# A change to a kernel

A Trainium2 kernel in raw Bass. Each change is traced through the code before it is run; then its result is given, and at the end why.

## The inputs

From the reference program:

~~~python
kernel_name = 'mk_conv_attn_hybrid_d4_conv_nhwc1024_r4_eb88f5'
~~~

The reference program's inputs, by name, type and shape:

~~~text
x: float32 [8, 16, 32, 256]
L0_conv_Wt: float32 [128, 256]
L0_conv_Wp: float32 [128, 256]
L0_conv_Wg: float32 [128, 256]
L0_conv_Ww: float32 [256, 128]
L0_conv_gamma: float32 [256]
L0_conv_beta: float32 [256]
L1_conv_Wt: float32 [128, 256]
L1_conv_Wp: float32 [128, 256]
L1_conv_Wg: float32 [128, 256]
L1_conv_Ww: float32 [256, 128]
L1_conv_gamma: float32 [256]
L1_conv_beta: float32 [256]
L2_attn_W_qkv: float32 [256, 384]
L2_attn_W_o: float32 [256, 256]
L2_ffn_proj_w: float32 [8, 256]
L2_ffn_proj_b: float32 [8]
L2_ffn_expert_bias: float32 [8]
L2_ffn_fc1_w: float32 [8, 512, 256]
L2_ffn_fc1_b: float32 [8, 512]
L2_ffn_fc2_w: float32 [8, 256, 512]
L2_ffn_fc2_b: float32 [8, 256]
L2_ffn_sh1_w: float32 [1024, 256]
L2_ffn_sh1_b: float32 [1024]
L2_ffn_sh2_w: float32 [256, 1024]
L2_ffn_sh2_b: float32 [256]
L3_attn_Wq: float32 [256, 256]
L3_attn_Wk: float32 [64, 256]
L3_attn_Wv: float32 [64, 256]
L3_attn_Wo: float32 [256, 256]
L3_attn_Wkc: float32 [4, 16]
L3_attn_Wg_slc: float32 [16, 256]
L3_attn_Wg_swa: float32 [16, 256]
L3_ffn_w1: float32 [8, 256, 1024]
L3_ffn_b1: float32 [8, 1024]
L3_ffn_w2: float32 [8, 1024, 256]
L3_ffn_b2: float32 [8, 256]
L3_ffn_gate_w: float32 [256, 8]
L3_ffn_gate_b: float32 [8]
L3_ffn_expert_biases: float32 [8]
~~~

## The kernel

This version passes the check below. Parts that the changes do not touch are left out, as marked.

~~~python
from contextlib import ExitStack
import numpy as np
import concourse.bass as bass
from concourse import mybir
F32 = mybir.dt.float32
F32R = mybir.dt.float32r
BF16 = mybir.dt.bfloat16
I32 = mybir.dt.int32
U32 = mybir.dt.uint32
ALU = mybir.AluOpType
ACT = mybir.ActivationFunctionType
AX = mybir.AxisListType
ds = bass.ds
P = 128
B, T, N, C = 8, 16, 32, 256
LAT = C // 2
S = T * N
TOK = B * S
KC = C // P
NT = TOK // P
TB = S // P
NH, NKV, HD = 16, 4, 16
GR = NH // NKV
# ... lines 24 to 28 left out
ROWS3 = 2 * P
SLOT_TILES = {2: E * ROOM, 3: EXPERT_TILES * ROWS3 // P}
DUMMY_ROWS = {2: ROOM * P, 3: 2 * P}
# ... lines 32 to 42 stand in the diff
    emb = np.concatenate([freqs, freqs], axis=-1)
    width_of = (np.arange(P) % 32 // GR, np.arange(P) % (HD // 2))
# ... lines 45 to 51 stand in the diff
        "c_expert": np.ascontiguousarray(np.broadcast_to(np.arange(E, dtype=np.float32), (P, E))),
        "c_tilestart": np.ascontiguousarray(np.broadcast_to(
            np.arange(EXPERT_TILES, dtype=np.float32) * ROWS3, (P, EXPERT_TILES))),
        "c_dummy2": (TOK + np.arange(P)[:, None] + np.arange(SLOT_TILES[2])[None, :] % ROOM * P).astype(np.float32),
        "c_dummy3": (TOK + np.arange(P)[:, None] + np.arange(SLOT_TILES[3])[None, :] % 2 * P).astype(np.float32),
        "c_bits": np.ascontiguousarray(np.broadcast_to(
# ... lines 58 to 69 left out
class Net:
    def __init__(self, nc, ctx, dram):
        self.nc, self.ctx, self.dram = nc, ctx, dram
        self.part, self.sems = 0, []
# ... lines 74 to 76 left out
        self.stats = self.sb("x_stats", [P, NT, 6], F32)
        self.xT = None
    def hold_channels(self, tag, ctx):
        self.xT = self.sb(f"{tag}_x_channels", [P, KC, TOK], F32, ctx)
    def go_on(self, engine):
        engine.sem_inc(self.going, 1)
    def sb(self, name, shape, dt, ctx=None):
        return (ctx or self.ctx).enter_context(self.nc.sbuf_tensor(name, shape, dt))
    def ps(self, name, shape, dt, ctx):
        return ctx.enter_context(self.nc.psum_tensor(name, shape, dt))
    def sem(self, name):
        semaphore = self.nc.alloc_semaphore(name=name)
        self.sems.append(semaphore)
        return semaphore
    def clear_semaphores(self):
# ... lines 92 to 95 left out
        self.going = self.sem(f"going{self.part}")
class Ahead:
    def __init__(self, net, name, ctx):
        self.net, self.name, self.ctx, self.pairs = net, name, ctx, []
        self.loaded = net.sem(f"{name}_loaded")
    def tile(self, name, shape, source=None, dt=F32):
        tile = self.net.sb(f"{self.name}_{name}", shape, dt, self.ctx)
        if source is not None:
            self.load(tile[:], source)
        return tile
# ... lines 106 to 110 left out
    def wait(self, engine):
        engine.wait_ge(self.loaded, 16 * len(self.pairs))
def load_tokens(net, ahead):
    nc = net.nc
    with ExitStack() as ctx:
        ring = [net.sb(f"load_ring{p}", [P, TB, C], F32, ctx) for p in range(2)]
        turned = net.ps("load_turned", [P, 2, KC, S], F32, ctx)
# ... lines 118 to 123 left out
        with nc.Block() as block:
            @block.sync
            def _(sp):
                sp.dma_start(net.ident[:, :], net.dram["c_ident"]).then_inc(const_in, 16)
                def load(b, p):
                    sp.dma_start(ring[p][:, :, :], x_tiles[:, ds(b * TB, TB), :]).then_inc(loaded[p], 16)
# ... lines 130 to 157 left out
            def _(act):
                with act.Fori(0, B // 2) as i:
                    for p in range(2):
                        act.wait_ge(turned_ready, i * 2 + p + 1)
                        act.activation(net.xT[:, 0, ds((i * 2 + p) * S, S)], turned[:, p, 0, :],
                                       ACT.Copy).then_inc(copied_a, 1)
            @block.vector
            def _(dve):
                with dve.Fori(0, B // 2) as i:
                    for p in range(2):
                        dve.wait_ge(turned_ready, i * 2 + p + 1)
                        dve.tensor_copy(net.xT[:, 1, ds((i * 2 + p) * S, S)],
                                        turned[:, p, 1, :]).then_inc(copied_v, 1)
# ... lines 171 to 183 left out
def token_stats(net, dve, b, done):
    for t in range(TB):
        dve.bn_stats(net.stats[:, ds(b * TB + t, 1), :], net.x[:, ds(b * TB + t, 1), :]).then_inc(done, 1)
def conv_weights(net, layer, ctx):
    ahead = Ahead(net, f"L{layer}_conv_weights", ctx)
    dram = net.dram
    ahead.w_in = ahead.tile("w_in", [P, 3, C])
# ... lines 191 to 197 stand in the diff
            ahead.load(ahead.affine[:, j, c:c + 1],
                       dram[f"L{layer}_conv_{w}"][c * P:(c + 1) * P].rearrange("(p a) -> p a", a=1))
    return ahead
# ... lines 201 to 246 stand in the diff
        sqrt_asked, sqrt_done = sem("sqrt_asked"), sem("sqrt_done")
        norm_step = sem("norm_step")
        norm_ready = sem("norm_ready")
        bn_done_a, bn_done_v = sem("bn_done_a"), sem("bn_done_v")
# ... lines 251 to 263 stand in the diff
                for j in range(3):
                    for k in range(KC):
                        bank, at = ((ps_s[:, 0, :], 2 * j + k) if 2 * j + k < 4 else (ps_s[:, 1, :], 2 * j + k - 4))
                        pe.transpose(bank[:, at * P:(at + 1) * P], w_in[:, j, k * P:(k + 1) * P], net.ident[:, :])
# ... lines 268 to 270 left out
                pe.wait_ge(w_ready, 2)
                def product(out, left, right, first=True, last=True):
                    (left_high, left_low), (right_high, right_low) = left, right
                    pe.matmul(out, left_low, right_high, start=first, stop=False)
                    pe.matmul(out, left_high, right_high, start=False, stop=False)
                    return pe.matmul(out, left_high, right_low, start=False, stop=last)
# ... lines 277 to 344 stand in the diff
                                                    normed[p][:, c, t * P:(t + 1) * P], net.ident[:, :])
                        last.then_inc(bn_turned, 1)
                    turn(0, 0, True)
                    turn(1, 1, True)
                    with pe.Fori(1, B // 2) as i:
                        for p in range(2):
# ... lines 351 to 393 stand in the diff
                if not to_tokens:
                    act.activation(net.xT[:, 0, :], net.xT[:, 0, :], ACT.Identity, bias=shift[:, 0:1],
                                   scale=scale[:, 0:1]).then_inc(bn_done_a, 1)
                else:
                    def norm0(b, p, first):
                        if not first:
                            act.wait_ge(bn_turned, b - 1)
                        act.activation(normed[p][:, 0, :], net.xT[:, 0, ds(b * S, S)], ACT.Identity,
# ... lines 402 to 408 stand in the diff
                    with act.Fori(1, B // 2) as i:
                        for p in range(2):
                            take(i * 2 + p - 2, p)
# ... lines 412 to 507 stand in the diff
                    s.did(dve.bn_aggr(mv[:, c, :], stats[:, c, :, :].rearrange("p b f -> p (b f)")))
                s.wait()
# ... lines 510 to 517 left out
                dve.tensor_tensor(shift, affine[:, 1, :], tmp, ALU.subtract).then_inc(norm_ready, 1)
                dve.wait_ge(norm_ready, 1)
                if not to_tokens:
                    dve.tensor_scalar(net.xT[:, 1, :], net.xT[:, 1, :], scale[:, 1:2], shift[:, 1:2],
                                      ALU.mult, ALU.add).then_inc(bn_done_v, 1)
                else:
                    def norm1(b, p, first):
                        if not first:
                            dve.wait_ge(bn_turned, b - 1)
                        dve.tensor_scalar(normed[p][:, 1, :], net.xT[:, 1, ds(b * S, S)], scale[:, 1:2], shift[:, 1:2],
                                          ALU.mult, ALU.add).then_inc(bn_done_v, 1)
# ... lines 529 to 542 left out
        first, second = conv_weights(net, 0, ctx), conv_weights(net, 1, ctx)
        load_tokens(net, first)
        conv_block(net, 0, False, first, ahead=second)
        conv_block(net, 1, True, second)
def layer_norm(net, tag, ahead, to_dram=None):
    nc = net.nc
    with ExitStack() as ctx:
        sb = lambda name, shape, dt=F32: net.sb(f"{tag}_{name}", shape, dt, ctx)
        sem = lambda name: net.sem(f"{tag}_{name}")
        mv = sb("mv", [P, NT, 2])
        var, root, rstd, tmp = (sb(n, [P, NT]) for n in ("var", "root", "rstd", "tmp"))
        normed = [sb(f"normed{p}", [P, TB, C]) for p in range(2)]
        turned = net.ps(f"{tag}_turned", [P, 2, KC, S], F32, ctx)
# ... lines 556 to 559 left out
        copied = sem("copied")
        stored = [sem(f"stored{p}") for p in range(2)]
        with nc.Block() as block:
            @block.vector
            def _(dve):
                for t in range(NT):
                    dve.bn_aggr(mv[:, t, :], net.stats[:, t, :]).then_inc(aggr_step, 1)
# ... lines 567 to 587 left out
            def _(pe):
                def turn(b, p, first):
                    pe.wait_ge(normed_ready, b + 1)
                    if not first:
                        pe.wait_ge(copied, b - 1)
# ... lines 593 to 603 left out
            def _(act):
                act.wait_ge(sqrt_asked, 1)
                act.activation(root[:, :], root[:, :], ACT.Sqrt).then_inc(sqrt_done, 1)
                with act.Fori(0, B // 2) as i:
                    for p in range(2):
                        act.wait_ge(turned_ready, i * 2 + p + 1)
                        act.activation(net.xT[:, :, ds((i * 2 + p) * S, S)], turned[:, p, :, :],
                                       ACT.Copy).then_inc(copied, 1)
# ... lines 612 to 624 left out
def qkv_weights(net, layer, ctx):
    ahead = Ahead(net, f"L{layer}_qkv_weights", ctx)
    dram = net.dram
    if layer == 2:
        ahead.plain = ahead.tile("plain", [P, KC, 3 * P], dram["L2_attn_W_qkv"].rearrange("(k p) n -> p k n", p=P))
    else:
        ahead.w_in = ahead.tile("w_in", [P, 3, C])
# ... lines 632 to 634 left out
        ahead.wg_in = ahead.tile("wg_in", [32, C])
        ahead.load(ahead.wg_in[0:16, :], dram["L3_attn_Wg_slc"])
        ahead.load(ahead.wg_in[16:32, :], dram["L3_attn_Wg_swa"])
        ahead.rope = ahead.tile("rope", [P, 4, S], dram["c_rope"])
    return ahead
def project_plain(net, weights, ahead, scratch, values):
    nc = net.nc
    tag = "L2_qkv"
    KV = NKV * HD
    PAIRS = B // 2
    with ExitStack() as ctx:
        sb = lambda name, shape, dt=F32: net.sb(f"{tag}_{name}", shape, dt, ctx)
        sem = lambda name: net.sem(f"{tag}_{name}")
# ... lines 648 to 657 left out
        w_ready = sem("w_ready")
        q_ready, q_high, q_rested, q_middle, q_low = (sem(f"q_{n}") for n in ("ready", "high", "rested", "middle", "low"))
        k_ready, k_high, k_rested, k_middle, k_low = (sem(f"k_{n}") for n in ("ready", "high", "rested", "middle", "low"))
# ... lines 661 to 663 left out
        with nc.Block() as block:
            @block.sync
            def _(sp):
# ... lines 667 to 673 left out
                def store_k(i):
                    sp.wait_ge(k_low, i + 1)
                    for u in range(2):
                        at = (2 * i + u) * KV
# ... lines 678 to 787 left out
def project_rotary(net, weights, ahead, scratch, values, gates):
    nc = net.nc
    tag = "L3_qkv"
    KV = NKV * HD
# ... lines 792 to 794 left out
    with ExitStack() as ctx:
        sb = lambda name, shape, dt=F32: net.sb(f"{tag}_{name}", shape, dt, ctx)
        sem = lambda name: net.sem(f"{tag}_{name}")
# ... lines 798 to 809 left out
        w_in, wg_in, rope = weights.w_in, weights.wg_in, weights.rope
        w_turned, w_ready = sem("w_turned"), sem("w_ready")
        ready, vg_ready, vg_copied, vg_turned = (sem(n) for n in ("ready", "vg_ready", "vg_copied", "vg_turned"))
        k_ready = sem("k_ready")
        cosines, sined, rotated, high, rested, middle, low = (
# ... lines 815 to 826 left out
        with nc.Block() as block:
            @block.sync
            def _(sp):
                ahead.start(sp)
                for n, o in enumerate(order):
                    sp.wait_ge(low, n + 1)
                    src = parts[n % 3]
                    if isinstance(o, str):
                        at = 4 * int(o[1]) * KV
# ... lines 836 to 931 left out
            def _(dve):
# ... lines 933 to 943 left out
                def rotate(n):
                    o = order[n]
                    at = 2 if isinstance(o, str) else 0
# ... lines 947 to 1005 left out
def attention(net, layer, weights, scratch, values, gates, out):
# ... lines 1007 to 1014 left out
    with ExitStack() as ctx:
        sb = lambda name, shape, dt=F32: net.sb(f"{tag}_{name}", shape, dt, ctx)
        sem = lambda name: net.sem(f"{tag}_{name}")
# ... lines 1018 to 1050 left out
        with nc.Block() as block:
# ... lines 1052 to 1113 left out
            def _(pe):
# ... lines 1115 to 1148 left out
                def weigh_values(u, j, kb, first):
# ... lines 1150 to 1155 left out
                    for r in range(GR):
                        src = {0: pr[:, r, :], 1: pr[:, GR + r, 0:3 * P],
# ... lines 1158 to 1229 left out
            def _(dve):
# ... lines 1231 to 1254 left out
                def split_tops(u, j, first):
# ... lines 1256 to 1258 left out
                    rows, src = top_rows[j % 2], ps_top[0:GR * TB, 0:P]
# ... lines 1260 to 1305 left out
    ahead = Ahead(net, f"L{layer}_out_weights", ctx)
    source = net.dram["L2_attn_W_o" if layer == 2 else "L3_attn_Wo"]
    ahead.w_in = ahead.tile("w_in", [P, KC, C], source.rearrange("(k p) c -> p k c", p=P))
    ahead.causal = ahead.tile("causal", [P, P], net.dram["c_causal"])
# ... lines 1310 to 1314 left out
        sb = lambda name, shape, dt=F32: net.sb(f"{tag}_{name}", shape, dt, ctx)
        sem = lambda name: net.sem(f"{tag}_{name}")
        w_in = weights.w_in
# ... lines 1318 to 1320 left out
        turned = net.ps(f"{tag}_turned", [P, KC, S], F32, ctx)
        w_ps = net.ps(f"{tag}_w_ps", [P, KC, C], F32, ctx)
        proj = [net.ps(f"{tag}_proj{p}", [P, TB, C], F32, ctx) for p in range(2)]
        w_turned, w_ready = sem("w_turned"), sem("w_ready")
        rows_ready = sem("rows_ready")
        turned_ready = sem("turned_ready")
        copied = sem("copied")
        projected = sem("projected")
        added = sem("added")
        stats_step = sem("stats_step")
# ... lines 1331 to 1350 left out
                def project(b, p, first):
                    pe.wait_ge(copied, b + 1)
                    if not first:
                        pe.wait_ge(added, b - 1)
                    for t in range(TB):
                        for k in range(KC):
                            last = pe.matmul(proj[p][:, t, :], rowsT[p][:, k, t * P:(t + 1) * P], w[:, k, :],
                                             start=k == 0, stop=k == KC - 1)
                    last.then_inc(projected, 1)
# ... lines 1360 to 1433 left out
    ahead = Ahead(net, f"L{layer}_route_constants", ctx)
    dram = net.dram
    ahead.room = ahead.tile("room", [P, C])
    if layer == 2:
        ahead.w_in = ahead.room[0:E, :]
        ahead.load(ahead.w_in, dram["L2_ffn_proj_w"])
        ahead.bits = ahead.tile("bits", [P, BITS, E], dram["c_bits"], I32)
        bias, expert_bias = dram["L2_ffn_proj_b"], dram["L2_ffn_expert_bias"]
    else:
        ahead.w_in = ahead.room[:, 0:KC * E].rearrange("p (k e) -> p k e", k=KC)
        ahead.load(ahead.w_in, dram["L3_ffn_gate_w"].rearrange("(k p) e -> p k e", p=P))
        bias, expert_bias = dram["L3_ffn_gate_b"], dram["L3_ffn_expert_biases"]
    ahead.bias_z = ahead.tile("bias_z", [P, E], bias.partition_broadcast(P))
    ahead.bias_row = ahead.tile("bias_row", [P, E], expert_bias.partition_broadcast(P))
    ahead.before = ahead.tile("before", [P, P], dram["c_before"])
    ahead.expert_no = ahead.tile("expert_no", [P, E], dram["c_expert"])
    if layer == 3:
        ahead.tile_start = ahead.tile("tile_start", [P, EXPERT_TILES], dram["c_tilestart"])
    ahead.dummy = ahead.tile("dummy", [P, SLOT_TILES[layer]], dram[f"c_dummy{layer}"])
    ahead.lane = ahead.tile("lane", [P, P], dram["c_lane"])
    return ahead
def route(net, layer, constants, tables, early_loads=(), shared=None):
# ... lines 1456 to 1459 left out
        sb = lambda name, shape, dt=F32: net.sb(f"{tag}_{name}", shape, dt, ctx)
        sem = lambda name: net.sem(f"{tag}_{name}")
# ... lines 1462 to 1480 left out
        w_in, bias_z, bias_row, before = constants.w_in, constants.bias_z, constants.bias_row, constants.before
        expert_no, lane, dummy = constants.expert_no, constants.lane, constants.dummy
        z, sig, key, first, second, chosen, tmp, weights = (
            late(n, by_tile) for n in ("z", "sig", "key", "first", "second", "chosen", "tmp", "weights"))
# ... lines 1485 to 1488 left out
        high, low = sb("high", [P, 2, NT]), sb("low", [P, 2, NT])
# ... lines 1490 to 1508 left out
        ps_out = net.ps(f"{tag}_ps_out", [P, 2, 2, S], F32, ctx)
# ... lines 1510 to 1515 left out
        w_turned, w_ready = sem("w_turned"), sem("w_ready")
# ... lines 1517 to 1531 left out
            def _(sp):
                for to, source in early_loads:
                    with nc.allow_non_contiguous_dma(reason="bias columns"):
                        sp.dma_start(to, source).then_inc(early_loaded, 16)
                if shared is not None:
                    shared.load(sp)
                if early_loads:
                    sp.wait_ge(early_loaded, len(early_loads) * 16)
# ... lines 1540 to 1612 left out
            def _(act):
                for h in range(2):
                    act.wait_ge(z_ready, h + 1)
                    act.activation(z_rows[h], ps_wide[:, h, :], ACT.Copy).then_inc(z_copied, 1)
                act.wait_ge(z_in, 1)
                act.activation(sig[:, :, :], z[:, :, :], ACT.Exp, scale=-1.0).then_inc(exp_done, 1)
                if shared is not None:
                    shared.activate(act)
# ... lines 1621 to 1890 left out
        self.net = net
        sb = lambda name, shape, dt=F32: net.sb(f"L2_shared_{name}", shape, dt, ctx)
        sem = lambda name: net.sem(f"L2_shared_{name}")
        def pair(name, shape):
            return tuple(sb(f"{name}_{part}", shape, F32R) for part in ("high", "low"))
# ... lines 1896 to 1904 left out
        self.full = [sb(f"full{j}", [P, S]) for j in range(self.RING)]
# ... lines 1906 to 1912 left out
        self.w_in = [sem(f"w_in{h}") for h in range(2)]
        self.turned, self.w_high, self.w_low = sem("turned"), sem("w_high"), sem("w_low")
# ... lines 1915 to 1922 left out
        dram, net = self.net.dram, self.net
# ... lines 1924 to 1928 left out
        with net.nc.allow_non_contiguous_dma(reason="bias columns"):
# ... lines 1930 to 1957 left out
    def product(self, pe, out, left, right, first, last):
        (left_high, left_low), (right_high, right_low) = left, right
        pe.matmul(out, left_low, right_high, start=first, stop=False)
        pe.matmul(out, left_high, right_high, start=False, stop=False)
        return pe.matmul(out, left_high, right_low, start=False, stop=last)
# ... lines 1963 to 1998 left out
        for g, ((high, low), full) in enumerate(self.weight_groups()):
# ... lines 2000 to 2016 left out
        high, low = self.x_parts[b % 2]
# ... lines 2018 to 2023 left out
        for g, ((high, low), full) in enumerate(self.weight_groups()):
# ... lines 2025 to 2028 left out
        row = self.b2_row[:, :].unsqueeze(1).to_broadcast([P, 2, C])
# ... lines 2030 to 2034 left out
    def add(self, dve, b):
        x_b = self.net.x[:, b * TB:(b + 1) * TB, :].rearrange("p (u t) c -> p u (t c)", u=2)
        dve.wait_ge(self.h_used, (b + 1) * self.SH)
        dve.tensor_tensor(x_b, self.out[:, b % 2, :, :], x_b, ALU.add).then_inc(self.added, 1)
# ... lines 2039 to 2055 left out
        self.net = net
        sb = lambda name, shape, dt=F32: net.sb(f"L3_staged_{name}", shape, dt, ctx)
# ... lines 2058 to 2063 left out
        net = self.net
# ... lines 2065 to 2069 left out
def staged_experts(net, rows, total, tables, staged):
    nc = net.nc
    tag = "L3_experts"
    FC = FF3 // P
    CH = 2
    W = CH * P
# ... lines 2076 to 2080 left out
        sb = lambda name, shape, dt=F32: net.sb(f"{tag}_{name}", shape, dt, ctx)
        sem = lambda name: net.sem(f"{tag}_{name}")
        def pair(name, shape):
            return tuple(sb(f"{name}_{part}", shape, F32R) for part in ("high", "low"))
# ... lines 2085 to 2087 left out
        xT = [pair(f"xT{j}", [P, KC, W]) for j in range(2)]
        full = sb("full", [P, FC, W])
# ... lines 2090 to 2107 left out
            def _(sp):
                for i in range(1, NS):
                    e = expert_of(sp, i)
                    if i >= 2:
                        sp.wait_ge(w1_low, KC * (i - 1))
                    sp.dma_start(staged.w1[i % 2][:, :, :], staged.w1_in[:, ds(e, 1)].rearrange("p a k f -> p (a k) f")
                                 ).then_inc(w1_in[i % 2], 16)
                    if i >= 2:
                        sp.wait_ge(w2_low, KC * (i - 1))
                    sp.dma_start(staged.w2[i % 2][:, :, :], staged.w2_in[:, ds(e, 1)].rearrange("p a j c -> p (a j) c")
                                 ).then_inc(w2_in[i % 2], 16)
# ... lines 2119 to 2147 left out
                def product(out, left, right, first, last):
                    (left_high, left_low), (right_high, right_low) = left, right
                    pe.matmul(out, left_low, right_high, start=first, stop=False)
                    pe.matmul(out, left_high, right_high, start=False, stop=False)
                    return pe.matmul(out, left_high, right_low, start=False, stop=last)
                def cut(parts, *at):
                    return tuple(part[at] for part in parts)
# ... lines 2155 to 2217 left out
                def split_x(i):
                    act.wait_ge(x_turned, i + 1)
                    if i >= 2:
                        act.wait_ge(h_ready, FC * (i - 1))
                    act.activation(xT[i % 2][0][:, :, :], ps_x[:, :, :], ACT.Copy).then_inc(x_high, 1)
# ... lines 2223 to 2266 left out
                def split_x(i):
                    high, low = xT[i % 2]
                    dve.wait_ge(x_high, i + 1)
                    dve.tensor_tensor(low[:, :, :], ps_x[:, :, :], high[:, :, :].bitcast(F32), ALU.subtract
                                      ).then_inc(x_low, 1)
# ... lines 2272 to 2308 left out
def roomy_experts(net, rows, total, tables):
    nc = net.nc
    tag = "L2_experts"
    FF, FC = 512, 4
    TILES = E * ROOM
    CH = 2
    W = CH * P
# ... lines 2316 to 2320 left out
        sb = lambda name, shape, dt=F32: net.sb(f"{tag}_{name}", shape, dt, ctx)
# ... lines 2322 to 2409 left out
                def product(out, left, right, first, last):
                    (left_high, left_low), (right_high, right_low) = left, right
                    pe.matmul(out, left_low, right_high, start=first, stop=False)
                    pe.matmul(out, left_high, right_high, start=False, stop=False)
                    return pe.matmul(out, left_high, right_low, start=False, stop=last)
                def cut(parts, *at):
                    return tuple(part[at] for part in parts)
# ... lines 2417 to 2482 left out
                def split_x(i):
                    act.wait_ge(x_turned, i + 1)
                    if i >= 2:
                        act.wait_ge(h_ready, FC * (i - 1))
                    act.activation(xT[i % 2][0][:, :, :], ps_x[:, :, :], ACT.Copy).then_inc(x_high, 1)
# ... lines 2488 to 2524 left out
                def split_x(i):
                    high, low = xT[i % 2]
                    dve.wait_ge(x_high, i + 1)
                    dve.tensor_tensor(low[:, :, :], ps_x[:, :, :], high[:, :, :].bitcast(F32), ALU.subtract
                                      ).then_inc(x_low, 1)
# ... lines 2530 to 2568 left out
        def _(sp):
            for b in range(B):
                sp.dma_start(net.x[:, b * TB:(b + 1) * TB, :],
                             total[b * S:(b + 1) * S, :].rearrange("(u p) c -> p u c", p=P)).then_inc(loaded[b], 16)
            for b in range(B):
                sp.wait_ge(loaded[b], 16)
        @block.vector
        def _(dve):
            for b in range(B):
                dve.wait_ge(loaded[b], 16)
                token_stats(net, dve, b, stats_step)
def ffn_block(net, layer, total):
    tag = f"L{layer}_moe"
    rows = net.nc.dram_tensor(f"{tag}_rows", (TOK, C), F32).ap()
# ... lines 2583 to 2610 left out
def kernel(**inputs):
# ... lines 2612 to 2616 left out
    dram = {k: nc.dram_tensor(k, v.shape, mybir.dt.from_np(v.dtype), kind="ExternalInput").ap()
# ... lines 2618 to 2623 left out
~~~

## The check

Each version is built for the chip and then run in the instruction-level simulator with its race detector on. The run must end, and the outputs must be finite and agree with the reference within bounds. A version can fail by a data race, a semaphore race, a deadlock, NaN or inf, wrong values, a read of memory that it has not written, or a refusal by the build. The simulator fills memory that was never written with NaN and refuses most reads of bytes that still belong to an earlier tile.

## Change 1, to the kernel above

~~~diff
--- before.py
+++ after.py
@@ -32,11 +32,10 @@
 BN_EPS = 1e-5
 LN_EPS = 1e-5
 def host_constants():
-    tok = np.arange(S)
-    same_time = tok[:, None] // N == tok[None, :] // N
-    same_joint = tok[:, None] % N == tok[None, :] % N
-    mix = (same_time / np.float32(N) + same_joint / np.float32(T)) / np.float32(T + N)
-    mix = mix.astype(np.float32).reshape(TB, P, S).transpose(1, 0, 2)
+    lane = np.arange(P)
+    same_time = lane[:, None] // N == lane[None, :] // N
+    same_joint = lane[:, None] % (P // T) == lane[None, :] % (P // T)
+    mask = np.stack([same_time / np.float32(N), same_joint / np.float32(T)], 1) / np.float32(T + N)
     q, k = np.arange(P)[:, None], np.arange(P)[None, :]
     inv = np.float32(1.0) / np.float32(10000.0) ** (np.arange(0, HD, 2, dtype=np.float32) / np.float32(HD))
     freqs = np.arange(S, dtype=np.float32)[:, None] * inv.astype(np.float32)
@@ -45,7 +44,7 @@
     rope = np.stack([f(emb).T[w] for w in width_of for f in (np.cos, np.sin)], 1)
     return {
         "c_ident": np.eye(P, dtype=np.float32),
-        "c_mix": np.ascontiguousarray(mix),
+        "c_mask": np.ascontiguousarray(mask.astype(np.float32)),
         "c_causal": np.where(k > q, np.float32(-1e30), np.float32(0)).astype(np.float32),
         "c_rope": np.ascontiguousarray(rope.astype(np.float32)),
         "c_before": (q < k).astype(np.float32),
@@ -191,7 +190,7 @@
     for j, w in enumerate(("Wt", "Wp", "Wg")):
         ahead.load(ahead.w_in[:, j, :], dram[f"L{layer}_conv_{w}"])
     ahead.ww_in = ahead.tile("ww_in", [P, KC, LAT], dram[f"L{layer}_conv_Ww"].rearrange("(k p) l -> p k l", p=P))
-    ahead.mix = ahead.tile("mix", [P, TB, S], dram["c_mix"])
+    ahead.mask = ahead.tile("mask", [P, 2, P], dram["c_mask"])
     ahead.affine = ahead.tile("affine", [P, 2, KC])
     for j, w in enumerate(("gamma", "beta")):
         for c in range(KC):
@@ -201,46 +200,48 @@
 def conv_block(net, layer, to_tokens, weights, ahead=None):
     nc = net.nc
     n_ = f"L{layer}"
+    JT = P // T
+    g_rows = nc.dram_tensor(f"{n_}_g_rows", (2, S, LAT), F32).ap()
     with ExitStack() as ctx:
         sb = lambda name, shape, dt=F32: net.sb(f"{n_}_{name}", shape, dt, ctx)
         sem = lambda name: net.sem(f"{n_}_{name}")
-        w_in, ww_in, mix, affine = weights.w_in, weights.ww_in, weights.mix, weights.affine
-        wT = [sb(f"wT_{part}", [P, KC, 3, LAT], F32R) for part in ("high", "low")]
+        w_in, ww_in, mask, affine = weights.w_in, weights.ww_in, weights.mask, weights.affine
+        wT = [sb(f"wT_{part}", [P, KC, 2, LAT], F32R) for part in ("high", "low")]
+        wgT = sb("wgT", [P, KC, LAT])
         wwT = [sb(f"wwT_{part}", [P, C], F32R) for part in ("high", "low")]
+        def ring(name, shape):
+            return [sb(f"{name}{p}", shape) for p in range(2)]
         def parts_of(name, shape):
             return [tuple(sb(f"{name}_{part}{p}", shape, F32R) for part in ("high", "low")) for p in range(2)]
-        xb_parts = parts_of("xb", [P, KC, S])
-        normed = [sb(f"normed{p}", [P, KC, S]) for p in range(2)] if to_tokens else None
-        theta, phi, g = parts_of("theta", [P, S]), parts_of("phi", [P, S]), parts_of("g", [P, TB, LAT])
-        mixed_full = [sb(f"mixed_full{p}", [P, TB, S]) for p in range(2)]
-        mixed = parts_of("mixed", [P, TB, S])
+        xb = parts_of("xb", [P, KC, S])
         st = parts_of("st", [P, S])
+        normed = ring("normed", [P, KC, S]) if to_tokens else None
+        theta, phi, st_full = ring("theta", [P, S]), ring("phi", [P, S]), ring("st_full", [P, S])
+        phi_joint = ring("phi_joint", [P, S])
+        g = [ring("g_by_time", [P, TB, LAT]), ring("g_by_joint", [P, TB, LAT])]
+        mixed = [ring("mixed_time", [P, TB, P]), ring("mixed_joint", [P, TB, P])]
         stats = sb("stats", [P, KC, B, 6])
         norm = sb("norm", [P, 12, KC])
         mv = sb("mv", [P, KC, 2])
-        turned = net.ps(f"{n_}_ps_turned", [P, S], F32, ctx)
+        ps_theta = net.ps(f"{n_}_ps_theta", [P, S], F32, ctx)
         ps_phi = net.ps(f"{n_}_ps_phi", [P, S], F32, ctx)
         ps_g = net.ps(f"{n_}_ps_g", [P, TB, LAT], F32, ctx)
         ps_s = net.ps(f"{n_}_ps_s", [P, 2, S], F32, ctx)
-        ps_st = net.ps(f"{n_}_ps_st", [P, S], F32, ctx)
-        ps_out = net.ps(f"{n_}_ps_out", [P, KC, S], F32, ctx)
-        ps_theta = turned
+        ps_st = net.ps(f"{n_}_ps_st", [P, 2, S], F32, ctx)
+        ps_out0 = net.ps(f"{n_}_ps_out", [P, S], F32, ctx)
+        ps_out = [ps_out0[:, :], ps_st[:, 1, :]]
         w_turned = sem("w_turned")
         w_ready = sem("w_ready")
         w_high = sem("w_high")
-        xb_ready = sem("xb_ready")
-        xb_low = sem("xb_low")
-        projected = sem("projected")
-        proj_copied = sem("proj_copied")
-        proj_low = sem("proj_low")
-        scored = sem("scored")
-        masked = sem("masked")
-        mixed_high = sem("mixed_high")
-        mixed_low_p = sem("mixed_low_p")
-        mixed_low_v = sem("mixed_low_v")
-        st_ready = sem("st_ready")
+        xb_high, xb_low = sem("xb_high"), sem("xb_low")
+        theta_ready, phi_ready, g_ready = sem("theta_ready"), sem("phi_ready"), sem("g_ready")
+        theta_copied, phi_copied, g_copied = sem("theta_copied"), sem("phi_copied"), sem("g_copied")
+        g_stored, g_turned = [sem(f"g_stored{p}") for p in range(2)], [sem(f"g_turned{p}") for p in range(2)]
+        scored = [sem("scored_time"), sem("scored_joint")]
+        masked = [sem("masked_time"), sem("masked_joint")]
+        st_ready = [sem("st_ready_time"), sem("st_ready_joint")]
         st_copied = sem("st_copied")
-        st_low = sem("st_low")
+        st_summed, st_high, st_low = sem("st_summed"), sem("st_high"), sem("st_low")
         out_ready = sem("out_ready")
         out_added = sem("out_added")
         stats_step = sem("stats_step")
@@ -251,13 +252,26 @@
         bn_turned = sem("bn_turned")
         bn_copied = sem("bn_copied")
         stats_done = sem("stats_done")
-        LOW_P = 2
         mean, var, root, inv, scale, shift, tmp = (norm[:, j, :] for j in range(7))
+        def by_joint(row):
+            return row.rearrange("p (i u j) -> p u i j", u=TB, j=JT)
         with nc.Block() as block:
             @block.sync
             def _(sp):
                 if ahead is not None:
                     ahead.start(sp)
+                for b in range(B):
+                    p, n = b % 2, b // 2 + 1
+                    sp.wait_ge(g_copied, b + 1)
+                    if b >= 2:
+                        sp.wait_ge(g_turned[p], 16 * TB * (n - 1))
+                    sp.dma_start(g_rows[p].rearrange("(t p) l -> p t l", p=P), g[0][p][:, :, :]).then_inc(g_stored[p], 16)
+                    sp.wait_ge(g_stored[p], 16 * n)
+                    if b >= 2:
+                        sp.wait_ge(st_ready[1], b - 1)
+                    for u in range(TB):
+                        sp.dma_start(g[1][p][:, u, :], g_rows[p].rearrange("(i u j) l -> u i j l", u=TB, j=JT)[u]
+                                     ).then_inc(g_turned[p], 16)
             @block.tensor
             def _(pe):
                 weights.wait(pe)
@@ -277,68 +291,79 @@
                 def cut(parts, *at):
                     return tuple(part[at] for part in parts)
                 every = slice(None)
-                def project(b, p, first):
-                    pe.wait_ge(xb_ready, b + 1)
+                def project(b):
+                    p = b % 2
+                    pe.wait_ge(xb_high, b + 1)
                     pe.wait_ge(xb_low, b + 1)
-                    for j, out in enumerate((ps_theta, ps_phi)):
-                        if not first:
-                            pe.wait_ge(proj_low, b * 3 + j - 2)
+                    for j, (out, copied, ready) in enumerate(((ps_theta, theta_copied, theta_ready),
+                                                              (ps_phi, phi_copied, phi_ready))):
+                        if b:
+                            pe.wait_ge(copied, b * (j + 1))
                         for k in range(KC):
-                            last = product(out[:, :], cut(wT, every, k, j, every), cut(xb_parts[p], every, k, every),
+                            last = product(out[:, :], cut(wT, every, k, j, every), cut(xb[p], every, k, every),
                                            k == 0, k == KC - 1)
-                        last.then_inc(projected, 1)
-                    if not first:
-                        pe.wait_ge(proj_low, b * 3)
+                        last.then_inc(ready, 1)
+                def make_g(b):
+                    if b:
+                        pe.wait_ge(g_copied, b)
                     for t in range(TB):
+                        at = slice(b * S + t * P, b * S + (t + 1) * P)
                         for k in range(KC):
-                            last = product(ps_g[:, t, :], cut(xb_parts[p], every, k, slice(t * P, (t + 1) * P)),
-                                           cut(wT, every, k, 2, every), k == 0, k == KC - 1)
-                    last.then_inc(projected, 1)
-                def score(b, p, first):
-                    pe.wait_ge(proj_low, b * 3 + 2)
-                    for kb in range(TB):
-                        if not (first and kb < 2):
-                            pe.wait_ge(masked, b * TB + kb - 1)
-                        product(ps_s[:, kb % 2, :], cut(phi[p], every, slice(kb * P, (kb + 1) * P)),
-                                cut(theta[p], every, every)).then_inc(scored, 1)
-                def weigh(b, p, first):
-                    pe.wait_ge(proj_low, b * 3 + 3)
-                    pe.wait_ge(mixed_low_p, b + 1)
-                    pe.wait_ge(mixed_low_v, b + 1)
-                    if not first:
-                        pe.wait_ge(st_low, b)
-                    for kb in range(TB):
-                        last = product(ps_st[:, :], cut(g[p], every, kb, every), cut(mixed[p], every, kb, every),
-                                       kb == 0, kb == TB - 1)
-                    last.then_inc(st_ready, 1)
-                def output(b, p, first):
+                            last = pe.matmul(ps_g[:, t, :], net.xT[:, k, at], wgT[:, k, :], start=k == 0, stop=k == KC - 1)
+                    last.then_inc(g_ready, 1)
+                def score(b):
+                    p = b % 2
+                    pe.wait_ge(theta_copied, b + 1)
+                    pe.wait_ge(phi_copied, 2 * b + 2)
+                    for m in range(2):
+                        if b:
+                            pe.wait_ge(masked[m], b)
+                        for t in range(TB):
+                            at = slice(t * P, (t + 1) * P)
+                            left = (phi, phi_joint)[m][p][:, at]
+                            right = theta[p][:, at] if m == 0 else by_joint(theta[p][:, :])[:, t]
+                            last = pe.matmul(ps_s[:, m, at], left, right, start=True, stop=True)
+                        last.then_inc(scored[m], 1)
+                def weigh(b):
+                    p = b % 2
+                    for m in range(2):
+                        pe.wait_ge(masked[m], b + 1)
+                        if m == 0:
+                            pe.wait_ge(g_copied, b + 1)
+                        else:
+                            pe.wait_ge(g_turned[p], 16 * TB * (b // 2 + 1))
+                        if b:
+                            pe.wait_ge(st_summed, b)
+                            if m == 1:
+                                pe.wait_ge(out_added, b * KC)
+                        for t in range(TB):
+                            last = pe.matmul(ps_st[:, m, t * P:(t + 1) * P], g[m][p][:, t, :], mixed[m][p][:, t, :],
+                                             start=True, stop=True)
+                        last.then_inc(st_ready[m], 1)
+                def output(b):
                     pe.wait_ge(st_low, b + 1)
-                    if not first:
-                        pe.wait_ge(out_added, b * KC)
+                    if b:
+                        pe.wait_ge(out_added, b * KC - 1)
                     for c in range(KC):
-                        product(ps_out[:, c, :], cut(wwT, every, slice(c * P, (c + 1) * P)),
-                                cut(st[p], every, every)).then_inc(out_ready, 1)
-                project(0, 0, True)
-                score(0, 0, True)
-                project(1, 1, False)
-                weigh(0, 0, True)
-                score(1, 1, False)
-                output(0, 0, True)
-                with pe.Fori(1, B // 2) as i:
-                    for p in range(2):
-                        project(i * 2 + p, p, False)
-                        weigh(i * 2 + p - 1, 1 - p, False)
-                        score(i * 2 + p, p, False)
-                        output(i * 2 + p - 1, 1 - p, False)
-                weigh(B - 1, 1, False)
-                output(B - 1, 1, False)
+                        product(ps_out[c], cut(wwT, every, slice(c * P, (c + 1) * P)),
+                                cut(st[b % 2], every, every)).then_inc(out_ready, 1)
+                for b in range(B + 1):
+                    if b < B:
+                        project(b)
+                    if b:
+                        weigh(b - 1)
+                    if b < B:
+                        make_g(b)
+                        score(b)
+                    if b:
+                        output(b - 1)
                 if to_tokens:
                     def turn(b, p, first):
                         pe.wait_ge(bn_done_a, b + 1)
                         pe.wait_ge(bn_done_v, b + 1)
                         if not first:
                             pe.wait_ge(bn_copied, b - 1)
-                        dst = (ps_out, ps_s)[p]
+                        dst = (ps_st, ps_s)[p]
                         for t in range(TB):
                             for c in range(KC):
                                 last = pe.transpose(dst[:, t // 2, (t % 2) * C + c * P:(t % 2) * C + (c + 1) * P],
@@ -351,43 +376,43 @@
                             turn(i * 2 + p, p, False)
             @block.scalar
             def _(act):
-                def fetch(b, p, first):
-                    if not first:
-                        act.wait_ge(projected, b * 3 - 3)
-                    act.activation(xb_parts[p][0][:, :, :], net.xT[:, :, ds(b * S, S)], ACT.Copy).then_inc(xb_ready, 1)
-                def copy_projections(b, p, first):
-                    for j, (src, dst) in enumerate(((ps_theta, theta), (ps_phi, phi), (ps_g, g))):
-                        act.wait_ge(projected, b * 3 + j + 1)
-                        if j == 0 and not first:
-                            act.wait_ge(st_ready, b - 1)
-                        act.activation(dst[p][0][:], src[:], ACT.Copy).then_inc(proj_copied, 1)
-                def copy_st(b, p):
-                    act.wait_ge(st_ready, b + 1)
-                    act.activation(st[p][0][:, :], ps_st[:, :], ACT.Copy).then_inc(st_copied, 1)
-                def copy_mixed(b, p, first):
-                    if not first:
-                        act.wait_ge(st_ready, b - 1)
-                    for kb in range(TB):
-                        act.wait_ge(masked, b * TB + kb + 1)
-                        act.activation(mixed[p][0][:, kb, :], mixed_full[p][:, kb, :], ACT.Copy).then_inc(mixed_high, 1)
-                def element(b, p, first=False, last=False):
-                    copy_projections(b, p, first)
-                    copy_st(b - 1, 1 - p)
-                    if not last:
-                        fetch(b + 1, 1 - p, False)
-                    copy_mixed(b, p, first)
+                def split_x(b):
+                    if b >= 2:
+                        act.wait_ge(phi_ready, b - 1)
+                    act.activation(xb[b % 2][0][:, :, :], net.xT[:, :, b * S:(b + 1) * S], ACT.Copy).then_inc(xb_high, 1)
+                def copy_projections(b):
+                    p = b % 2
+                    act.wait_ge(theta_ready, b + 1)
+                    if b >= 2:
+                        act.wait_ge(scored[1], b - 1)
+                    act.activation(theta[p][:, :], ps_theta[:, :], ACT.Copy).then_inc(theta_copied, 1)
+                    act.wait_ge(phi_ready, b + 1)
+                    act.activation(phi[p][:, :], ps_phi[:, :], ACT.Copy).then_inc(phi_copied, 1)
+                    act.activation(phi_joint[p][:, :].rearrange("p (u i j) -> p u i j", u=TB, j=JT),
+                                   by_joint(ps_phi[:, :]), ACT.Copy).then_inc(phi_copied, 1)
+                def copy_g(b):
+                    p = b % 2
+                    act.wait_ge(g_ready, b + 1)
+                    if b >= 2:
+                        act.wait_ge(st_ready[0], b - 1)
+                        act.wait_ge(g_stored[p], 16 * (b // 2))
+                    act.activation(g[0][p][:, :, :], ps_g[:, :, :], ACT.Copy).then_inc(g_copied, 1)
+                def split_st(b):
+                    act.wait_ge(st_summed, b + 1)
+                    if b >= 2:
+                        act.wait_ge(out_ready, KC * (b - 1))
+                    act.activation(st[b % 2][0][:, :], st_full[b % 2][:, :], ACT.Copy).then_inc(st_high, 1)
                 act.wait_ge(w_ready, 2)
-                fetch(0, 0, True)
-                fetch(1, 1, True)
-                copy_projections(0, 0, True)
-                copy_mixed(0, 0, True)
-                element(1, 1, first=True)
-                with act.Fori(1, B // 2 - 1) as i:
-                    for p in range(2):
-                        element(i * 2 + p, p)
-                element(B - 2, 0)
-                element(B - 1, 1, last=True)
-                copy_st(B - 1, 1)
+                split_x(0)
+                for b in range(B + 1):
+                    if b + 1 < B:
+                        split_x(b + 1)
+                    if b < B:
+                        copy_projections(b)
+                    if b:
+                        split_st(b - 1)
+                    if b < B:
+                        copy_g(b)
                 act.wait_ge(sqrt_asked, 1)
                 act.activation(root, root, ACT.Sqrt).then_inc(sqrt_done, 1)
                 act.wait_ge(norm_ready, 1)
@@ -402,7 +427,7 @@
                                        bias=shift[:, 0:1], scale=scale[:, 0:1]).then_inc(bn_done_a, 1)
                     def take(b, p):
                         act.wait_ge(bn_turned, b + 1)
-                        act.activation(net.x[:, ds(b * TB, TB), :], (ps_out, ps_s)[p][:, :, :].rearrange(
+                        act.activation(net.x[:, ds(b * TB, TB), :], (ps_st, ps_s)[p][:, :, :].rearrange(
                             "p b (t c) -> p (b t) c", c=C), ACT.Copy).then_inc(bn_copied, 1)
                     norm0(0, 0, True)
                     norm0(1, 1, True)
@@ -412,96 +437,63 @@
                             norm0(i * 2 + p, p, False)
                     take(B - 2, 0)
                     take(B - 1, 1)
-            @block.gpsimd
-            def _(pool):
-                def low_x(b, p):
-                    pool.wait_ge(xb_ready, b + 1)
-                    net.go_on(pool)
-                    pool.tensor_tensor(xb_parts[p][1][:, :, :], net.xT[:, :, ds(b * S, S)],
-                                       xb_parts[p][0][:, :, :].bitcast(F32), ALU.subtract
-                                       ).then_inc(xb_low, 1)
-                def low_mixed(b, p):
-                    for kb in range(LOW_P):
-                        pool.wait_ge(mixed_high, b * TB + kb + 1)
-                        net.go_on(pool)
-                        last = pool.tensor_tensor(mixed[p][1][:, kb, :], mixed_full[p][:, kb, :],
-                                                  mixed[p][0][:, kb, :].bitcast(F32), ALU.subtract)
-                    last.then_inc(mixed_low_p, 1)
-                low_x(0, 0)
-                low_x(1, 1)
-                low_mixed(0, 0)
-                low_x(2, 0)
-                low_mixed(1, 1)
-                with pool.Fori(1, B // 2 - 1) as i:
-                    for p in range(2):
-                        low_x(i * 2 + p + 1, 1 - p)
-                        low_mixed(i * 2 + p, p)
-                low_x(B - 1, 1)
-                low_mixed(B - 2, 0)
-                low_mixed(B - 1, 1)
             @block.vector
             def _(dve):
                 dve.wait_ge(w_turned, 1)
-                pairs = [([w[:, :, :, :].rearrange("p k j l -> p j k l")[:, 0:2, :, :] for w in wT],
+                dve.tensor_copy(wgT[:, :, :], ps_s[:, 1, 0:2 * P].rearrange("p (k l) -> p k l", k=KC)).then_inc(w_ready, 1)
+                pairs = [([w[:, :, :, :].rearrange("p k j l -> p j k l") for w in wT],
                           ps_s[:, 0, :].rearrange("p (j k l) -> p j k l", j=2, k=KC)),
-                         ([w[:, :, 2, :] for w in wT], ps_s[:, 1, 0:2 * P].rearrange("p (k l) -> p k l", k=KC)),
                          ([w[:, :] for w in wwT], ps_s[:, 1, 2 * P:4 * P])]
                 for (high, _), full in pairs:
                     dve.tensor_copy(high, full).then_inc(w_high, 1)
                 for n, ((high, low), full) in enumerate(pairs):
                     dve.wait_ge(w_high, n + 1)
                     last = dve.tensor_tensor(low, full, high.bitcast(F32), ALU.subtract)
-                last.then_inc(w_ready, 2)
+                last.then_inc(w_ready, 1)
                 weights.wait(dve)
-                def mask(b, p, first, tiles):
-                    if not first and 0 in tiles:
-                        dve.wait_ge(mixed_low_p, b - 1)
-                        dve.wait_ge(mixed_low_v, b - 1)
-                    for kb in tiles:
-                        dve.wait_ge(scored, b * TB + kb + 1)
-                        dve.tensor_tensor(mixed_full[p][:, kb, :], ps_s[:, kb % 2, :], mix[:, kb, :],
-                                          ALU.mult).then_inc(masked, 1)
+                def low_x(b):
+                    high, low = xb[b % 2]
+                    dve.wait_ge(xb_high, b + 1)
+                    dve.tensor_tensor(low[:, :, :], net.xT[:, :, b * S:(b + 1) * S], high[:, :, :].bitcast(F32),
+                                      ALU.subtract).then_inc(xb_low, 1)
+                def sum_st(b):
+                    p = b % 2
+                    dve.wait_ge(st_ready[0], b + 1)
+                    dve.tensor_copy(st_full[p][:, :], ps_st[:, 0, :]).then_inc(st_copied, 1)
+                    dve.wait_ge(st_ready[1], b + 1)
+                    dve.wait_ge(st_copied, b + 1)
+                    full = by_joint(st_full[p][:, :])
+                    turned = ps_st[:, 1, :].rearrange("p (u i j) -> p u i j", u=TB, j=JT)
+                    dve.tensor_tensor(full, turned, full, ALU.add).then_inc(st_summed, 1)
+                def low_st(b):
+                    high, low = st[b % 2]
+                    dve.wait_ge(st_high, b + 1)
+                    dve.tensor_tensor(low[:, :], st_full[b % 2][:, :], high[:, :].bitcast(F32), ALU.subtract
+                                      ).then_inc(st_low, 1)
+                def apply_mask(b):
+                    for m in range(2):
+                        dve.wait_ge(scored[m], b + 1)
+                        dve.tensor_tensor(mixed[m][b % 2][:, :, :], ps_s[:, m, :].rearrange("p (t q) -> p t q", q=P),
+                                          mask[:, m:m + 1, :].to_broadcast([P, TB, P]), ALU.mult).then_inc(masked[m], 1)
                 def add(b):
                     for c in range(KC):
                         dve.wait_ge(out_ready, b * KC + c + 1)
-                        x_c = net.xT[:, c, ds(b * S, S)]
-                        dve.tensor_tensor(x_c, ps_out[:, c, :], x_c, ALU.add).then_inc(out_added, 1)
+                        x_c = net.xT[:, c, b * S:(b + 1) * S]
+                        dve.tensor_tensor(x_c, ps_out[c], x_c, ALU.add).then_inc(out_added, 1)
                         dve.wait_ge(out_added, b * KC + c + 1)
-                        dve.bn_stats(stats[:, c, ds(b, 1), :], x_c).then_inc(stats_step, 1)
-                def low_projections(b, p, which):
-                    for j in which:
-                        src, dst = ((ps_theta, theta), (ps_phi, phi), (ps_g, g))[j]
-                        dve.wait_ge(proj_copied, b * 3 + j + 1)
-                        dve.tensor_tensor(dst[p][1][:], src[:], dst[p][0][:].bitcast(F32), ALU.subtract
-                                          ).then_inc(proj_low, 1)
-                def low_st(b, p):
-                    dve.wait_ge(st_copied, b + 1)
-                    dve.tensor_tensor(st[p][1][:, :], ps_st[:, :], st[p][0][:, :].bitcast(F32), ALU.subtract
-                                      ).then_inc(st_low, 1)
-                def low_mixed(b, p):
-                    for kb in range(LOW_P, TB):
-                        dve.wait_ge(mixed_high, b * TB + kb + 1)
-                        last = dve.tensor_tensor(mixed[p][1][:, kb, :], mixed_full[p][:, kb, :],
-                                                 mixed[p][0][:, kb, :].bitcast(F32), ALU.subtract)
-                    last.then_inc(mixed_low_v, 1)
-                def element(b, p, first=False):
-                    low_projections(b, p, (0, 1))
-                    mask(b, p, first, (0, 1))
-                    low_st(b - 1, 1 - p)
-                    mask(b, p, first, range(2, TB))
-                    low_projections(b, p, (2,))
-                    low_mixed(b, p)
-                    add(b - 1)
-                low_projections(0, 0, (0, 1))
-                mask(0, 0, True, range(TB))
-                low_projections(0, 0, (2,))
-                low_mixed(0, 0)
-                element(1, 1, first=True)
-                with dve.Fori(1, B // 2) as i:
-                    for p in range(2):
-                        element(i * 2 + p, p)
-                low_st(B - 1, 1)
-                add(B - 1)
+                        dve.bn_stats(stats[:, c, b:b + 1, :], x_c).then_inc(stats_step, 1)
+                low_x(0)
+                for b in range(B + 1):
+                    if b:
+                        sum_st(b - 1)
+                    if b + 1 < B:
+                        low_x(b + 1)
+                    if b:
+                        low_st(b - 1)
+                    if b < B:
+                        apply_mask(b)
+                    if b:
+                        add(b - 1)
                 s = Order(dve, norm_step)
                 dve.wait_ge(stats_step, B * KC)
                 for c in range(KC):
~~~

### Trace

1. Hunks in order.
- Host constants: `c_mix` becomes `c_mask` [128,2,128], and `tok` goes.
- `conv_weights`: `ahead.mask` [P,2,P].
- `conv_block` head: DRAM `g_rows` (2,512,128), `wT` cut to two projections, fp32 `wgT`, rings `theta`, `phi`, `phi_joint`, `st_full`, `g`, `mixed`, new PSUM names and semaphores.
- Sync block: a store and four reloads of g per batch.
- Tensor block: `project`, `make_g`, `score`, `weigh`, `output`, with `turn` now into `ps_st`.
- Scalar block: `split_x`, `copy_projections`, `copy_g`, `split_st`, with `take` reading `ps_st`.
- Gpsimd block removed. Vector block rewritten. All batch loops of `conv_block` ahead of its normalisation are now Python loops.

2. Is the algebra the same? Token = i*32 + u*8 + j, where i is time and the joint is u*8+j. Time tiles hold 128 consecutive tokens, four whole time steps, so `lane // N` marks equal time. Joint tile u has lane = i*8+j, and `lane % (P // T)` is lane % 8, the same joint within u. No same-joint pair crosses tiles. The old mix was the sum of both terms, diagonal included, and the new code adds both products. `np.stack(..., 1)` gives [128,2,128], matching `[P, 2, P]`.

3. Layouts. `phi_joint` is written as (u i j) from `by_joint(ps_phi)` [P,4,16,8], so columns `at` of tile t are tile u=t in (i,j) order. Theta's moving operand is `by_joint(theta)[:, t]`, [P,16,8], in the same order, with 128 elements against 128 output columns. The reload `"(i u j) l -> u i j l"` puts token i*32+u*8+j on lane i*8+j of slot u. `sum_st` reads bank 1 as (u i j) and adds into `by_joint(st_full)`. These agree.

4. Is every operand legal? PSUM: theta 1, phi 1, g 1, s 2, st 2, out0 1, eight banks of 2 KiB, as before. GpSimd no longer takes part. The add has one PSUM input and three free dims; the weight split's `tensor_tensor` also uses three. Matmul outputs are 128 or 512 fp32. Every non-leading SBUF dim stays in its row. Two shape pairs differ in rank: the matmul's [P,128] output with a [P,16,8] moving operand, and the DMA's [128,128] destination with a [16,8,128] source. Element counts and order match, and the last DMA dim is 512 contiguous bytes. The Trainium skill does not say what the builder compares, so some doubt stays here.

5. SBUF: `mix` was 8 KiB per layer and is now 1 KiB. The mixed buffers fall from 48 KiB to 8 KiB and theta/phi/g shrink, so space falls.

6. Weight preparation. Bank 0 of `ps_s` holds j=0,1 and bank 1's first 256 columns hold j=2, the source of `wgT`. The copy adds 1 to `w_ready` and the final low subtract adds 1, so `pe.wait_ge(w_ready, 2)` means both. `score(0)` overwrites `ps_s` only after that. Ww at columns 256 to 511 is placed in left-out lines that this change does not alter.

7. Does `xb` survive its readers? `split_x(2)` waits `phi_ready` ≥ 1, after project(0), whose phi product follows theta on a queue where matmuls complete in program order. Project(0) had waited `xb_low`, so the Vector read of high is done as well. `low_x(2)` waits `xb_high` ≥ 3, behind the same chain. `split_x(7)` waits 6, which is project(5). `make_g` reads `net.xT` directly; add(b) alters that slice only after `out_ready`, raised after make_g(b) on PE.

8. Projections. project(1) waits `theta_copied` ≥ 1 and `phi_copied` ≥ 2, so both phi copies of batch 0 have ended. score(1) waits 2 and 4. `copy_projections(2)` waits `scored[1]` ≥ 1, after both scores of batch 0, releasing theta, phi and phi_joint. b=7 waits 6, after score(5).

9. The g path. Batch 0: `g_copied` 1, store, `g_stored[0]` 16, then four reloads to `g_turned[0]` 64. weigh(0) waits 16*4*1 = 64. Batch 2: n=2; SP waits `g_turned[0]` ≥ 64 before overwriting `g_rows[0]`, `g_stored[0]` ≥ 32 before reading it back, and `st_ready[1]` ≥ 1 before overwriting `g[1][0]`. weigh(2) waits 128. Batch 7: waits 192, 64 and `st_ready[1]` ≥ 6; weigh(7) waits 256. Four DMAs share one semaphore, a hazard when a partial count is trusted, but here every wait is on the full total of all issued ones. `copy_g(2)` waits `st_ready[0]` ≥ 1 and `g_stored[0]` ≥ 16, so both readers of `g[0][0]` have finished. make_g(b) waits `g_copied` ≥ b.

10. Can the shared bank `ps_st[:, 1]` be hit twice? weigh(1), m=1, waits `st_summed` ≥ 1 and `out_added` ≥ 2: add(0) has read both chunks. output(1) waits `st_low` ≥ 2, which follows `st_high` and `st_summed` 2, so Vector has read the joint sum; its other wait is `out_added` ≥ 1, enough for `ps_out0`, since chunk 1's reader was covered by weigh(1)'s wait of 2. At b=7 the values are 14 and 13. Bank 0 is guarded by `st_summed`. No engine pair meets on a bank.

11. Scores, masks and st. score(b) waits `masked[m]` ≥ b. `apply_mask(2)` overwrites `mixed[m][0]`; sum_st(1) earlier on Vector waited both `st_ready` ≥ 2, beyond weigh(0). `sum_st` waits `st_copied` before reading `st_full` in place, the semaphore that a same-engine read-after-write needs. sum_st(2) overwrites `st_full[0]` after low_st(0) waited `st_high` ≥ 1, ACT's read being done. `split_st(2)` waits `out_ready` ≥ 2, after output(0). The Vector mask read follows `weights.wait(dve)`.

12. Deadlock? PE 0: project, make_g, score. ACT 0: split_x(1), projections, copy_g. Vector 0: low_x(1), mask(0). Iteration 1: project(1) needs `xb_low` 2, given. weigh(0) needs masks and `g_turned`, given by SP. sum_st(0) feeds split_st(0), which waits on nothing behind it; low_st(0) follows. PE make_g(1) needs `g_copied` 1, score(1) needs ACT's projections(1), which precede split_st(0). mask(1), output(0) and add(0) follow. copy_g(1) comes after split_st(0), and its reader is weigh(1) in iteration 2. Iteration 8 has only weigh(7), sum, split, low, output and add. No cycle.

13. After the loop, `turn` writes `ps_st` and `take` reads it; `bn_done` implies statistics are complete, which need add(7). `normed` is a list as before. Total `stats_step` is 16 = B*KC. Another use of `tok` or `c_mix` could sit only in left-out lines; none printed has one.

14. Numerics: scores, g and weighing are now plain fp32 matmuls; x, wT, wwT and st keep their three-product splits. Single-group tiles with `start=True` clear only bits, and a g group finishes k=1 before the next start, so no partial sum is lost.

15. Weighing: nothing printed yields a race, stall or wrong value. The riskiest new access is output chunk 1 in `ps_st[:, 1, :]`, closed by `pe.wait_ge(out_added, b * KC)` in `weigh` and `pe.wait_ge(st_low, b + 1)`. The residual risk is a build refusal over the rank mismatches of step 4. The forecast is a pass.

Verdict before the run: it passes the check (chance of passing: 80 in 100).

### Result

The version passed the check.

## Why change 1 passed

A near version failed with a data race:

~~~text
RaceCondition: Single-core race (core 0)
READ(L0_g_by_time0) without proper synchronization with prior op WRITE(L0_g_by_time0) which is Activation instruction #14, but this READ is only synchronized with Activation instructions through #13.
Prior Instruction I-800 : ACT Activation wait:S[L0_g_ready]>=1 out=[dt.float32@L0_g_by_time0_set:[[512, 128], [1, 512]]] in=[dt.float32@L0_ps_g_set:[[512, 128], [1, 512]], 0, 1, 0] func=ActivationFunctionType.Copy  update:S[L0_g_copied]++1
[cut]
~~~

From that version to this one:

~~~diff
--- before.py
+++ after.py
@@ -329,5 +329,7 @@
                     for m in range(2):
                         pe.wait_ge(masked[m], b + 1)
-                        if m == 1:
+                        if m == 0:
+                            pe.wait_ge(g_copied, b + 1)
+                        else:
                             pe.wait_ge(g_turned[p], 16 * TB * (b // 2 + 1))
                         if b:
~~~

The place where this version could most easily break is `weigh`, m = 0, whose matmuls read `g[0][p]`. Scalar writes that buffer in `copy_g`. `pe.wait_ge(g_copied, b + 1)` keeps the read behind the write.

No other wait reaches that copy in time:
- For b = 0, `project(1)` runs just before `weigh(0)`. It needs `xb_high` 2, `xb_low` 2, `theta_copied` 1 and `phi_copied` 2, all raised by Scalar work before `copy_g(0)` or by Vector work that does not need it.
- `masked[0]` ≥ 1 proves only that the scores were masked, and those need theta and phi alone.
- `g_turned[p]` does imply the copy, through the store that waits for `g_copied`, but it is waited for only at m = 1, after the m = 0 matmuls.
- `make_g(1)` waits for `g_copied` 1, but after `weigh(0)`.

The near version lacks exactly this wait. Its message names I-800, which waits `L0_g_ready` ≥ 1, writes `L0_g_by_time0` and increments `L0_g_copied`: this is `copy_g(0)`. The read is ordered only through Activation #13, and the write is #14. The printed message cuts off the reader; it is likely the first m = 0 matmul of `weigh(0)`, because the sync engine's store does wait for `g_copied`. The rule is in the message: a read must be synchronized with the prior write.

On a chip. No chip run of this version is shown, and a pass in the simulator leaves that open.

The trace in hindsight. The forecast was right. One detail of step 5 is false: g does not shrink, since it had four buffers of 2 KiB per partition (high and low, two each) and still has four (by time and by joint, two each). The conclusion that SBUF use falls stands, because the mixed buffers alone save 40 KiB. The recounted numbers of steps 8 to 11 hold: waits 64, 128, 192 and 256 on `g_turned`, 14 and 13 on `out_added`, 6 on `scored[1]`.

The pass rested on steps 7 to 12, but there is a gap. Step 9 covers the rewrite of `g[0]`, the reload and the m = 1 wait, yet never quotes `pe.wait_ge(g_copied, b + 1)`, the m = 0 read-after-write guard that the near version shows to be decisive. Step 15 named another access, the chunk in `ps_st[:, 1, :]`, as riskiest.

The result settles the doubt of step 4: the build accepts the [P,16,8] moving operand and the reload's differing ranks. Steps 6 and 13 leaned in part on left-out lines.

To carry over. When a software pipeline splits one copy semaphore into several and moves a consumer ahead of the next producer step, check for each operand of each matmul that a wait at or before that read counts its own copy or implies it; here a mask or a later reload wait does not cover it.
